# A change to a kernel

A Trainium2 kernel in Tile for eight cores. Each change is traced through the code before it is run; then its result is given, and at the end why.

## The inputs

From the reference program:

~~~python
kernel_name = 'mk_macaron_d1_jaxref_r4_767e16'
_drawn_inputs = setup_float32
def setup_float32(seed: int=0):
    np.random.seed(seed)
    _w = jnp.asarray
    def _L0_attn_setup():
        import jax, jax.numpy as jnp
        import numpy as np
        EMBED = 256
        HEADS = 16
        key = jax.random.key(0)
        ks = jax.random.split(key, 6)
        N, S = (1, 1024)
        half = EMBED // 2
        x = jax.random.normal(ks[0], (N, S, EMBED), dtype=jnp.float32)
        Wq = jax.random.normal(ks[1], (half, half), dtype=jnp.float32) * 0.02
        Wk = jax.random.normal(ks[2], (half, half), dtype=jnp.float32) * 0.02
        Wv = jax.random.normal(ks[3], (half, half), dtype=jnp.float32) * 0.02
        Wo = jax.random.normal(ks[4], (EMBED, half), dtype=jnp.float32) * 0.02
        bo = jnp.zeros((EMBED,), dtype=jnp.float32)
        return {'x': x, 'Wq': Wq, 'Wk': Wk, 'Wv': Wv, 'Wo': Wo, 'bo': bo}
    _L0_attn_in = _L0_attn_setup()
    def _L0_ffn_setup():
        import jax, jax.numpy as jnp
        import numpy as np
        B, N, D = (4, 512, 256)
        SPARSITY = 0.01
        key = jax.random.key(0)
        k1, k2, k3 = jax.random.split(key, 3)
        x = jax.random.normal(k1, (B, N, D), dtype=jnp.float32)
        spatial = jax.random.normal(k2, (D, D), dtype=jnp.float32) * 0.02
        freq = jnp.fft.fft(spatial, axis=-1)
        k = int(D * SPARSITY)
        mag = jnp.abs(freq)
        kth = jax.lax.top_k(mag, k)[0][:, -1:]
        w_sparse = jnp.where(mag >= kth, freq, 0.0 + 0j)
        bias = jax.random.normal(k3, (D,), dtype=jnp.float32) * 0.01
        return {'x': x, 'w_freq_real': jnp.real(w_sparse).astype(jnp.float32), 'w_freq_imag': jnp.imag(w_sparse).astype(jnp.float32), 'bias': bias}
    _L0_ffn_in = _L0_ffn_setup()
    _d = {'L0_attn_x': _L0_attn_in['x'], 'L0_attn_Wq': _L0_attn_in['Wq'], 'L0_attn_Wk': _L0_attn_in['Wk'], 'L0_attn_Wv': _L0_attn_in['Wv'], 'L0_attn_Wo': _L0_attn_in['Wo'], 'L0_attn_bo': _L0_attn_in['bo'], 'L0_ffn_w_freq_real': _L0_ffn_in['w_freq_real'], 'L0_ffn_w_freq_imag': _L0_ffn_in['w_freq_imag'], 'L0_ffn_bias': _L0_ffn_in['bias']}
    _x0 = _d['L0_attn_x']
    _d['L0_attn_x'] = jax.random.normal(jax.random.fold_in(jax.random.key(0), 1), (8, 512, 256), dtype=_x0.dtype)
    del _x0
    return _d
def setup_float32(seed=0):
    import zlib
    import numpy as np
    out = dict(_drawn_inputs(seed))
    spreads = {'L0_attn_bo': (0.0, 0.1)}
    factors = {'L0_attn_Wq': 8.0,
     'L0_attn_Wk': 8.0,
     'L0_attn_Wv': 8.0,
     'L0_attn_Wo': 8.0,
     'L0_ffn_bias': 6.884}
    for name, (base, spread) in spreads.items():
        noise = np.random.default_rng([zlib.crc32(name.encode()), seed]).standard_normal(out[name].shape)
        drawn = base * np.exp(spread * noise) if base else spread * noise
        out[name] = jnp.asarray(drawn.astype(out[name].dtype))
    for name, factor in factors.items():
        out[name] = (out[name] * factor).astype(out[name].dtype)
    return out
def setup_inputs():
    return {k: jnp.asarray(v).astype(jnp.bfloat16) for k, v in setup_float32(0).items()}
~~~

## The kernel

This version passes the check below.

~~~python
import numpy as np
import ml_dtypes
import concourse.bass as bass
import concourse.tile as tile
from concourse import mybir
BF = mybir.dt.bfloat16
F32 = mybir.dt.float32
ALU = mybir.AluOpType
ACTF = mybir.ActivationFunctionType
PSUM = bass.MemoryType.PSUM
S, D, HD = 512, 256, 128
EPS = 1e-5
BANK = 2048
SAFE_LO, SAFE_HI = 2.0**-90, 2.0**90
def input_shard_spec():
    return {"L0_attn_x": (("core_a", "core_b", "hbm"), None, None)}
def _dft_table():
    n = np.arange(256)
    th = 2.0 * np.pi * ((n[:128, None] * n[None, :]) % 256) / 256.0
    c, s = np.cos(th), np.sin(th)
    cz = c.copy()
    cz[0] = 0.0
    (ce, co), (se, so), (ze, zo) = ((m[:, 0::2], m[:, 1::2]) for m in (c, s, cz))
    return np.concatenate([ce, se, -ce, co, so, -co, -so, ze, zo], axis=1).astype(ml_dtypes.bfloat16)
def _small_table():
    p = np.arange(128)
    diags = [np.diag(((p % 32) // 8 == j).astype(np.float64)) for j in range(4)]
    rows = np.zeros((128, 256))
    rows[0, :] = 0.5
    rows[1, 128:] = 1.0
    first = np.zeros((128, 256))
    first[0, :] = 1.0
    return np.concatenate([np.eye(128), rows, first] + diags, axis=1).astype(ml_dtypes.bfloat16)
def kernel(tc, ins, outs):
    nc = tc.nc
    x_in, out = ins["L0_attn_x"], outs[0]
    dft = nc.inline_tensor(_dft_table(), "dft_table")
    small = nc.inline_tensor(_small_table(), "small_table")
    head_rows = nc.inline_tensor(np.repeat(np.eye(16), 8, axis=0).astype(np.float32), "head_rows")
    groups = [list(range(8))]
    ET = mybir.EngineType
    with (
        tc.sbuf_pool(name="const", bufs=1) as cp,
        tc.sbuf_pool(name="work", bufs=1) as wp,
        tc.sbuf_pool(name="ptiles", bufs=10) as pp,
        tc.sbuf_pool(name="tail", bufs=2) as tp,
        tc.sbuf_pool(name="exact", bufs=1) as xp,
        tc.tile_pool(name="psum", bufs=1, space=PSUM) as ps,
        tc.manual_schedule(engines={ET.PE, ET.Activation, ET.DVE, ET.Pool}),
    ):
        def bank(name, b, shape, dtype=F32):
            return ps.tile(shape, dtype, name=name, offset=b * BANK)
        nc.scalar.preload_act_table_set("natural_log_exp_and_others")
        cs = cp.tile([128, 9, 128], BF, name="cs")
        w = [cp.tile([128, 2, D], BF, name=f"w{i}") for i in range(2)]
        xs = [cp.tile([128, 2, D], BF, name=f"xs{h}") for h in range(2)]
        sm = cp.tile([128, 1152], BF, name="sm")
        rows = cp.tile([128, D], BF, name="rows")
        warm = cp.tile([128, 512], BF, name="warm")
        nc.vector.memset(warm[:], 0.0)
        nc.vector.memset(rows[:], 0.0)
        xv = x_in[0].rearrange("(t p) d -> p t d", p=128)
        dfv = dft.rearrange("p (b c) -> p b c", c=128)
        nc.sync.dma_start(out=w[0][:], in_=ins["L0_ffn_w_freq_real"].rearrange("(t p) o -> p t o", p=128))
        nc.scalar.dma_start(out=w[1][:], in_=ins["L0_ffn_w_freq_imag"].rearrange("(t p) o -> p t o", p=128))
        nc.sync.dma_start(out=cs[:, 0:3, :], in_=dfv[:, 0:3, :])
        nc.scalar.dma_start(out=cs[:, 3:6, :], in_=dfv[:, 3:6, :])
        nc.sync.dma_start(out=xs[0][:], in_=xv[:, 0:2, :])
        nc.scalar.dma_start(out=sm[:, 0:640], in_=small[:, 0:640])
        nc.scalar.dma_start(out=xs[1][:], in_=xv[:, 2:4, :])
        nc.sync.dma_start(out=cs[:, 6:9, :], in_=dfv[:, 6:9, :])
        nc.gpsimd.dma_start(out=rows[0:1, :], in_=ins["L0_ffn_bias"][None, :])
        nc.gpsimd.dma_start(out=rows[1:2, :], in_=ins["L0_attn_bo"][None, :])
        wqkv = cp.tile([128, 3, HD], BF, name="wqkv")
        for i, n in enumerate(["L0_attn_Wq", "L0_attn_Wk", "L0_attn_Wv"]):
            nc.gpsimd.dma_start(out=wqkv[:, i, :], in_=ins[n][:, :])
        bo_c = cp.tile([128, 2], BF, name="bo_c")
        nc.gpsimd.dma_start(out=bo_c[:], in_=ins["L0_attn_bo"].rearrange("(t p) -> p t", p=128))
        nc.sync.dma_start(out=sm[:, 640:1152], in_=small[:, 640:1152])
        wo = cp.tile([128, 2, HD], BF, name="wo")
        nc.sync.dma_start(out=wo[:], in_=ins["L0_attn_Wo"].rearrange("(t p) h -> p t h", p=128))
        bias_b = cp.tile([128, D], BF, name="bias_b")
        nc.sync.dma_start(out=bias_b[:], in_=ins["L0_ffn_bias"][None, :].to_broadcast((128, D)))
        ident = sm[:, 0:128]
        selectors = (sm[:, 128:256], sm[:, 256:384])
        first_row = sm[:, 384:640]
        diags = sm[:, 640:1152]
        eps_t = cp.tile([128, 1], F32, name="eps_t")
        nc.vector.memset(eps_t[:], EPS)
        nhalf = cp.tile([128, 2], F32, name="nhalf")
        nc.vector.memset(nhalf[:], -0.5)
        off = cp.tile([128, 128], BF, name="off")
        off_last = cp.tile([128, 64], BF, name="off_last")
        ones = cp.tile([128, 128], BF, name="ones")
        nc.vector.memset(ones[:], 1.0)
        mean = cp.tile([128, 128], BF, name="mean")
        nc.vector.memset(mean[:], 1.0 / 256)
        rowc = cp.tile([128, D], BF, name="rowc")
        nc.vector.memset(rowc[:], 0.0)
        vm = [cp.tile([128, 4, 2, HD], BF, name=f"vm{i}") for i in range(2)]
        om = cp.tile([128, 4, HD], BF, name="om")
        for i in range(2):
            nc.vector.memset(vm[i][:], 0.0)
        nc.vector.memset(om[:], 0.0)
        for j in range(4):
            nc.vector.memset(om[:, j, :].rearrange("p (c e) -> p c e", e=32)[:, :, 8 * j : 8 * j + 8], 1.0)
        hb = cp.tile([128, D], F32, name="hb")
        z1 = [wp.tile([128, D], BF, name=f"z1_{t}") for t in range(4)]
        z1t = [wp.tile([128, 2, 256], BF, name=f"z1t{h}") for h in range(2)]
        mm_w = [wp.tile([128, D], BF, name=f"mm_w{i}") for i in range(2)]
        womat = wp.tile([128, 2 * D], BF, name="womat")
        womat_c = wp.tile([128, D], BF, name="womat_c")
        means = wp.tile([128, 2], F32, name="means")
        nmean = cp.tile([128, 128], BF, name="nmean")
        nc.gpsimd.memset(nmean[:], -1.0 / 256)
        wqm = wp.tile([128, 512], BF, name="wqm")
        wkvt = wp.tile([128, 2, HD], BF, name="wkvt")
        mmc = [wp.tile([128, D], BF, name=f"mmc{i}") for i in range(2)]
        fold = [[wp.tile([128, D], BF, name=f"fold{i}{e}") for e in range(2)] for i in range(2)]
        xc = [wp.tile([128, D], BF, name=f"xc{t}") for t in range(4)]
        sq = [wp.tile([128, 2, 128], BF, name=f"sq{t}") for t in range(2)] + [wp.tile([128, 2, 256], BF, name="sq2")]
        rsb = [wp.tile([128, 128], F32, name=f"rsb{i}") for i in range(2)]
        bo_f = cp.tile([128, 2], F32, name="bo_f")
        xtb = [wp.tile([128, 2, 256], BF, name=f"xtb{h}") for h in range(2)]
        ones_f = cp.tile([128, 128], F32, name="ones_f")
        nc.gpsimd.memset(ones_f[:], 1.0)
        pks0 = wp.tile([128, 128], F32, name="pks0")
        ve2 = wp.tile([128, 2], F32, name="ve2")
        rs2 = wp.tile([128, 2], F32, name="rs2")
        diag2 = [wp.tile([128, 128], F32, name=f"diag2{n}") for n in range(2)]
        negm = wp.tile([1, 1], F32, name="negm")
        m256 = cp.tile([1, 128], F32, name="m256")
        nc.gpsimd.memset(m256[:], -256.0)
        rmf = wp.tile([128, 3], F32, name="rmf")
        rm = wp.tile([128, 2], BF, name="rm")
        xm = wp.tile([128, 4], F32, name="xm")
        junk0 = wp.tile([1, D], BF, name="junk0")
        at = [wp.tile([128, 512], BF, name=f"at{i}") for i in range(2)]
        x1ct = wp.tile([128, 2, S], BF, name="x1ct")
        z2t = [wp.tile([128, n], BF, name=f"z2t_{i}") for i, n in enumerate((128, 128, 256))]
        kt_s = [wp.tile([128, n], BF, name=f"kt_{i}") for i, n in enumerate((128, 128, 256))]
        qm = [wp.tile([128, 4, 128], BF, name=f"qm{b}") for b in range(4)]
        mv1 = [wp.tile([128, 2, 2], F32, name=f"mv1_{h}") for h in range(2)]
        rs1 = [wp.tile([128, 2], F32, name=f"rs1_{h}") for h in range(2)]
        def z2t_of(t):
            return z2t[t][:] if t < 2 else z2t[2][:, (t - 2) * 128 : (t - 1) * 128]
        def k_of(t):
            return kt_s[t][:] if t < 2 else kt_s[2][:, (t - 2) * 128 : (t - 1) * 128]
        def rstd(dst, var, on_act=True):
            if on_act:
                nc.scalar.activation(dst, var, ACTF.Ln, bias=eps_t[0 : dst.shape[0], :])
                nc.scalar.activation(dst, dst, ACTF.Exp, scale=-0.5)
            else:
                nc.gpsimd.tensor_scalar(out=dst, in0=var, scalar1=EPS, scalar2=1.0, op0=ALU.add, op1=ALU.mult)
                nc.gpsimd.tensor_tensor(out=dst, in0=dst, in1=nhalf[0 : dst.shape[0], 0 : dst.shape[1]], op=ALU.pow)
        def stats(dst, src, name):
            st = wp.tile([128, 6], F32, name=name)
            nc.vector.bn_stats(out=st[:], in_=src)
            return lambda: nc.vector.bn_aggr(out=dst, in_=st[:])
        def xhat(t):
            h, n = divmod(t, 2)
            nc.vector.tensor_scalar(
                out=z1[t][:], in0=xs[h][:, n, :], scalar1=mv1[h][:, n, 0:1], scalar2=rs1[h][:, n : n + 1],
                op0=ALU.subtract, op1=ALU.mult,
            )
        def mm(out_, lhsT, rhs, start, stop, **kw):
            nc.tensor.matmul(out_, lhsT=lhsT, rhs=rhs, start=start, stop=stop, skip_group_check=True, **kw)
        wps = bank("wps", 7, [128, 512])
        for _ in range(6):
            mm(wps[:], warm[:, 0:128], warm[:], True, True)
        for i in range(2):
            nc.vector.memset(w[i][0:1, 0, :], 0.0)
            for e, op in enumerate((ALU.add, ALU.subtract)):
                nc.vector.tensor_tensor(out=fold[i][e][:], in0=w[i][:, 0, :], in1=w[i][:, 1, :], op=op)
        nc.scalar.activation(junk0[:], rows[0:1, :], ACTF.Copy, scale=-1.0 / 256, accum_out=negm[:])
        nc.scalar.activation(rowc[0:1, :], rows[0:1, :], ACTF.Identity, bias=negm[:])
        pa = [bank(f"pa{i}", i, [128, 2, 256]) for i in range(2)]
        for e in range(2):
            for ot in range(2):
                mm(pa[ot][:, e, :], fold[0][e][:, ot * 128 : ot * 128 + 128], cs[:, 3 * e : 3 * e + 2, :], e == 0, False)
        for ot in range(2):
            for e in range(2):
                mm(
                    pa[ot][:, e, :], fold[1][e][:, ot * 128 : ot * 128 + 128], cs[:, 3 * e + 1 : 3 * e + 3, :],
                    False, True,
                )
        ph = bank("ph", 2, [128, 256])
        mm(ph[:], warm[:, 0:128], warm[:, 0:256], True, True)
        def ln1_stats(t):
            h, n = divmod(t, 2)
            return stats(mv1[h][:, n, :], xs[h][:, n, :], f"st1_{t}")
        def xcentred(t):
            h, n = divmod(t, 2)
            nc.gpsimd.tensor_scalar(
                out=xc[t][:], in0=xs[h][:, n, :], scalar1=mv1[h][:, n, 0:1], scalar2=1.0, op0=ALU.subtract, op1=ALU.mult
            )
        natural = [
            (at[ot][:].rearrange("p (c m t) -> p t c m", c=2, t=2), pa[ot][:].rearrange("p t (c m) -> p t c m", c=2))
            for ot in range(2)
        ]
        def natural_copy(eng, ot, c):
            eng(out=natural[ot][0][:, :, c], in_=natural[ot][1][:, :, c])
        for ag in [ln1_stats(0), ln1_stats(1)]:
            ag()
        natural_copy(nc.scalar.copy, 0, 1)
        natural_copy(nc.scalar.copy, 0, 0)
        rstd(rs1[0][:], mv1[0][:, :, 1])
        natural_copy(nc.vector.tensor_copy, 1, 0)
        natural_copy(nc.vector.tensor_copy, 1, 1)
        xcentred(0)
        xcentred(1)
        nc.gpsimd.tensor_copy(out=bo_f[:], in_=bo_c[:])
        xhat(0)
        xhat(1)
        def z1_transpose(h):
            for n in range(2):
                pt = bank(f"pt{h}{n}", (3, 0, 5, 4)[2 * h + n], [128, 2, 128], BF)
                for dt in range(2):
                    nc.tensor.transpose(pt[:, dt, :], z1[2 * h + n][:, dt * 128 : dt * 128 + 128], ident)
                yield z1t[h][:, :, n * 128 : n * 128 + 128], pt[:]
        xt = {}
        def xt_part(i, b, pre=(0, 1), main=True):
            tiles = [(0,), (1,), (2, 3)][i]
            h, cn = tiles[0] // 2, 128 * len(tiles)
            c0 = tiles[0] % 2 * 128
            if 0 in pre:
                xt[i] = bank(f"xt{i}", b, [128, 2, cn])
            for dt in pre:
                mm(xt[i][:, dt, :], rowc[:, dt * 128 : dt * 128 + 128], sm[:, 128 : 128 + cn], dt == 0, False)
                for m, t in enumerate(tiles):
                    mm(xt[i][:, dt, m * 128 : m * 128 + 128], xc[t][:, dt * 128 : dt * 128 + 128], ident, False, False)
            for kt in range(2 if main else 0):
                for dt in range(2):
                    mm(
                        xt[i][:, dt, :], mmc[kt][:, dt * 128 : dt * 128 + 128], z1t[h][:, kt, c0 : c0 + cn],
                        False, kt == 1,
                    )
        def transposed_weight(i, b):
            pw = bank(f"pw{i}", b, [128, HD], BF)
            nc.tensor.transpose(pw[:], wqkv[:, 1 + i, :], ident)
            return lambda: nc.vector.tensor_copy(out=wkvt[:, i, :], in_=pw[:])
        pm = [bank(f"pm{i}", 4 + i, [128, D]) for i in range(2)]
        rhs2 = {(0, 0): cs[:, 7:9, :], (0, 1): cs[:, 1:5:3, :], (1, 0): cs[:, 0:6:5, :], (1, 1): cs[:, 1:7:5, :]}
        for n, (ot, ri) in enumerate([(0, 1), (0, 0), (1, 0), (1, 1)]):
            for jt in range(2):
                lo = ri * 256 + jt * 128
                mm(pm[jt][:], at[ot][:, lo : lo + 128], rhs2[ot, ri], n == 0, n == 3)
            if n == 0:
                transposed_weight(0, 2)()
        for n, z1c in enumerate(z1_transpose(0)):
            if n == 0:
                nc.vector.tensor_copy(out=z1c[0], in_=z1c[1])
                xt_part(0, 6, main=False)
        ag1 = [ln1_stats(2)]
        nc.vector.tensor_copy(out=z1c[0], in_=z1c[1])
        ag1.append(ln1_stats(3))
        def m_evac(dst, jt, on_act):
            o_ = dst[jt][:].rearrange("p (m t) -> p t m", t=2)
            i_ = pm[jt][:].rearrange("p (t m) -> p t m", t=2)
            if on_act:
                nc.scalar.mul(out=o_, in_=i_, mul=0.5 / 256)
            else:
                nc.vector.tensor_scalar(out=o_, in0=i_, scalar1=0.5 / 256, scalar2=None, op0=ALU.mult)
        m_evac(mmc, 0, True)
        m_evac(mmc, 1, True)
        pwq = bank("pwq", 2, [128, 512])
        xt_part(0, 6, pre=())
        mm(pwq[:], wqkv[:, 0, :], diags, True, True)
        wv_copy = transposed_weight(1, 1)
        nc.scalar.activation(sq[0][:], xt[0][:], ACTF.Square)
        nc.scalar.copy(out=wqm[:], in_=pwq[:])
        for ag in ag1:
            ag()
        nc.vector.tensor_copy(out=xtb[0][:, 0, 0:128], in_=xt[0][:, 0, :])
        wv_copy()
        xt_part(1, 7, main=False)
        xt_part(1, 7, pre=())
        pvar = bank("pvar", 3, [128, 128])
        for dt in range(2):
            mm(pvar[:], mean[:], sq[0][:, dt, :], dt == 0, dt == 1)
        nc.vector.tensor_copy(out=xtb[0][:, :, 128:], in_=xt[1][:])
        nc.vector.tensor_tensor(out=sq[1][:], in0=xtb[0][:, :, 128:], in1=xtb[0][:, :, 128:], op=ALU.mult)
        rstd(rs1[1][:], mv1[1][:, :, 1], False)
        pq = [bank(f"pq0_{i}", 1 + i, [128, 2, 128]) for i in range(2)]
        pk = bank("pk0", 0, [128, 128])
        mm(pk[:], wkvt[:, 0, :], xtb[0][:, 0, 0:128], True, True)
        for i in range(2):
            for j in range(2):
                jj = 2 * i + j
                mm(pq[i][:, j, :], wqm[:, jj * 128 : jj * 128 + 128], xtb[0][:, 0, 0:128], j == 0, True)
        for jt in range(2):
            mm(pm[jt][:], at[0][:, jt * 128 : jt * 128 + 128], first_row, False, True)
        nc.scalar.activation(rsb[0][:], pvar[:], ACTF.Ln, bias=eps_t[:])
        nc.scalar.copy(out=pks0[:], in_=pk[:])
        nc.scalar.activation(rsb[0][:], rsb[0][:], ACTF.Exp, scale=-0.5)
        m_evac(mm_w, 0, True)
        pvar1 = bank("pvar1", 7, [128, 128])
        for dt in range(2):
            mm(pvar1[:], mean[:], sq[1][:, dt, :], dt == 0, dt == 1)
        nc.gpsimd.tensor_tensor(out=kt_s[0][:], in0=pks0[:], in1=rsb[0][:], op=ALU.mult)
        pk1 = bank("pk1", 4, [128, 128])
        mm(pk1[:], wkvt[:, 0, :], xtb[0][:, 0, 128:], True, True)
        for i in range(2):
            nc.vector.tensor_tensor(
                out=qm[0][:, 2 * i : 2 * i + 2, :], in0=pq[i][:],
                in1=rsb[0][:].unsqueeze(1).to_broadcast((128, 2, 128)), op=ALU.mult,
            )
        xcentred(2)
        xcentred(3)
        nc.scalar.copy(out=xtb[0][:, 1, 0:128], in_=xt[0][:, 1, :])
        nc.scalar.activation(rsb[1][:], pvar1[:], ACTF.Ln, bias=eps_t[:])
        nc.scalar.activation(rsb[1][:], rsb[1][:], ACTF.Exp, scale=-0.5)
        xhat(2)
        xhat(3)
        m_evac(mm_w, 1, False)
        nc.vector.tensor_tensor(out=kt_s[1][:], in0=pk1[:], in1=rsb[1][:], op=ALU.mult)
        for i in (1, 0):
            nc.gpsimd.tensor_tensor(
                out=z2t[i][:], in0=xtb[0][:, 0, i * 128 : i * 128 + 128], in1=rsb[i][:], op=ALU.mult
            )
        groups_av = [(b, [k], b * 128, 128) for b, k in ((0, 0), (0, 1), (1, 0), (1, 1), (0, 2), (0, 3), (1, 2), (1, 3))]
        groups_av += [(2, [k], 256, 128) for k in range(4)] + [(3, [k], 384, 128) for k in range(2)]
        groups_av += [(3, [2, 3], q0, 64) for q0 in (448, 384)]
        sizes = [2] * 5 + [3] * 16 + [2] * 3
        first_bank = [0, 2, 0, 4, 0] + [3, 0] * 8 + [4, 0, 2]
        units = [range(sum(sizes[:u]), sum(sizes[: u + 1])) for u in range(len(sizes))]
        pts = {}
        last_e = []
        def emit_last_e():
            e = ps.tile([128, 4, 512], F32, name="e_last", offset=first_bank[-2] * BANK)
            b, kts, q0, qn = groups_av[-1]
            for n, kt in enumerate(kts):
                for c in range(4):
                    rsl = slice(32 * c, 32 * c + 32)
                    mm(
                        e[:, c, n * 256 : n * 256 + 256].rearrange("p (j q) -> p j q", j=4), k_of(kt)[rsl, :],
                        qm[b][rsl, :, q0 % 128 : q0 % 128 + qn], n == 0, True,
                    )
            last_e.append(e)
        def last_exp(lo, j0, js):
            p = pp.tile([128, 3, 512], BF, name="p", tag="p")
            pv = p[:, 0:2, :].rearrange("p a b -> p (a b)")[:, 0 : 4 * js * 64].rearrange("p (c f) -> p c f", c=4)
            nc.scalar.activation(pv, last_e[0][:, :, lo : lo + js * 64], ACTF.Exp, scale=0.25)
            for c in range(4):
                for j in range(js):
                    pts[60 + c, lo // 256, j0 + j] = pv[:, c, j * 64 : j * 64 + 64]
        def emit_e(u):
            nb = sizes[u]
            e = ps.tile([128, nb, 512], F32, name=f"e{u}", offset=first_bank[u] * BANK)
            for jh in range(2 if u == 0 else 0):
                for i, sb in enumerate(units[u]):
                    rsl = slice(32 * sb, 32 * sb + 32)
                    mm(
                        e[:, i, jh * 256 : jh * 256 + 256].rearrange("p (j q) -> p j q", j=2), kt_s[0][rsl, :],
                        qm[0][rsl, 2 * jh : 2 * jh + 2, :], jh == 0, True,
                    )
            for i, sb in enumerate(units[u] if u else ()):
                b, kts, q0, qn = groups_av[sb // 4]
                rsl = slice(32 * (sb % 4), 32 * (sb % 4) + 32)
                for n, kt in enumerate(kts):
                    mm(
                        e[:, i, n * 4 * qn : (n + 1) * 4 * qn].rearrange("p (j q) -> p j q", j=4), k_of(kt)[rsl, :],
                        qm[q0 // 128][rsl, :, q0 % 128 : q0 % 128 + qn], n == 0, True,
                    )
            p = pp.tile([128, 3, 512], BF, name="p", tag="p")
            nc.scalar.activation(p[:, 0:nb, :], e[:], ACTF.Exp, scale=0.25)
            for i, sb in enumerate(units[u]):
                _, kts, _, qn = groups_av[sb // 4]
                for n in range(len(kts)):
                    for j in range(4):
                        pts[sb, n, j] = p[:, i, (n * 4 + j) * qn : (n * 4 + j + 1) * qn]
        def emit_av(g, od, pieces=(0, 1), heads=range(4), start=False):
            b, kts, q0, qn = groups_av[g]
            c0 = q0 % 128
            for n, kt in enumerate(kts):
                if n not in pieces:
                    continue
                for j in heads:
                    for kind in range(2):
                        for c in range(4):
                            csl = slice(32 * c, 32 * c + 32)
                            lhsT = vm[kt // 2][:, j, kt % 2, csl] if kind == 0 else om[:, j, csl]
                            mm(
                                od[csl, kind, c0 : c0 + qn], lhsT, pts[4 * g + c, n, j],
                                (start or b > 1 and kt == 0) and j == 0 and kind == 0, True, tile_position=(0, csl.start),
                            )
        def busy(od, n, start=False):
            for _ in range(n):
                mm(od, warm[:, 0:128], warm[:, 0:256], start, True)
        emit_e(0)
        emit_e(1)
        xt_part(2, 6, main=False)
        for o_, i_ in list(z1_transpose(1)):
            nc.vector.tensor_copy(out=o_, in_=i_)
        def values(i, b, more):
            pv_all = bank(f"pv{i}", b, [128, 262])
            pv = pv_all[:, 0:256].rearrange("p (t c) -> p t c", t=2)
            for t in range(2):
                mm(pv[:, t, :], z2t_of(2 * i + t), wkvt[:, 1, :], t == 0, True)
            rest = more(pv_all[:, 256:])
            for j in range(4):
                nc.vector.tensor_copy(
                    out=vm[i][:, j, :, :].rearrange("p t (c e) -> p (t c) e", e=32)[:, :, 8 * j : 8 * j + 8],
                    in_=pv.rearrange("p t (c e) -> p (t c) e", e=32)[:, :, 8 * j : 8 * j + 8],
                )
            rest()
        def with_bo(h):
            for dt in range(2):
                nc.gpsimd.tensor_scalar(
                    out=x1ct[:, dt, h * 256 : h * 256 + 256], in0=xtb[h][:, dt, :], scalar1=bo_f[:, dt : dt + 1],
                    scalar2=1.0, op0=ALU.add, op1=ALU.mult,
                )
        def queries(b, bk):
            pq_ = bank(f"pq{b}", bk, [128, 4, 128])
            for j in range(4):
                mm(pq_[:, j, :], wqm[:, j * 128 : j * 128 + 128], z2t_of(b), j == 0, True)
            nc.vector.tensor_copy(out=qm[b][:], in_=pq_[:])
        queries(1, 7)
        emit_e(2)
        emit_e(3)
        xt_part(2, 6, pre=())
        nc.vector.tensor_copy(out=xtb[1][:], in_=xt[2][:])
        nc.vector.tensor_tensor(out=sq[2][:], in0=xtb[1][:], in1=xtb[1][:], op=ALU.mult)
        pwm = bank("pwm", 7, [128, 2 * D])
        for et in range(2):
            mm(pwm[:, et * 128 : et * 128 + 128], wo[:, et, :], ident, et == 0, True)
        for et in range(2):
            mm(pwm[:, D:], wo[:, et, :], mm_w[et][:], False, et == 1)
        emit_e(4)
        pkv = bank("pkv", 6, [128, 512])
        mm(pkv[:, 258:], warm[:, 0:128], warm[:, 0:254], True, True)
        pks = wp.tile([128, 256], F32, name="pks")
        mm(pkv[:, 0:256], wkvt[:, 0, :], xtb[1][:, 0, :], False, True)
        def second_half_3():
            pv = pkv[:, 256:258]
            for n in range(2):
                for dt in range(2):
                    mm(pv[:, n : n + 1], sq[2][:, dt, n * 128 : n * 128 + 128], mean[:, 0:1], False, dt == 1)
            nc.vector.tensor_scalar(out=ve2[:], in0=pv, scalar1=EPS, scalar2=None, op0=ALU.add)
            nc.gpsimd.tensor_tensor(out=rs2[:], in0=ve2[:], in1=nhalf[:], op=ALU.pow)
        def diagonals():
            for n in range(2):
                nc.vector.tensor_scalar(
                    out=diag2[n][:], in0=ident, scalar1=rs2[:, n : n + 1], scalar2=None, op0=ALU.mult
                )
        def second_half_4():
            prs = bank("prs", 7, [128, 256])
            for n in range(2):
                mm(prs[:, n * 128 : n * 128 + 128], ones_f[:], diag2[n][:], n == 0, True)
            for n in range(2):
                c = slice(n * 128, n * 128 + 128)
                nc.vector.tensor_tensor(out=kt_s[2][:, c], in0=pks[:, c], in1=prs[:, c], op=ALU.mult)
            nc.vector.tensor_tensor(out=z2t[2][:], in0=xtb[1][:, 0, :], in1=prs[:], op=ALU.mult)
        def norm(b, od, c0=0, qn=128, final=False):
            src_d, src_o = od[:, 1, c0 : c0 + qn], od[:, 0, c0 : c0 + qn]
            if not final:
                ods = tp.tile([128, 2, qn], F32, name="ods", tag=f"ods{qn}")
                nc.vector.tensor_copy(out=ods[:], in_=od[:, :, c0 : c0 + qn])
                src_d, src_o = ods[:, 1, :], ods[:, 0, :]
            rd = tp.tile([128, qn], F32, name="rd", tag=f"rd{qn}")
            nc.vector.reciprocal(out=rd[:], in_=src_d)
            att = tp.tile([128, qn], BF, name="att", tag=f"att{qn}")
            nc.vector.tensor_mul(out=att[:], in0=src_o, in1=rd[:])
            clamped = tp.tile([128, qn], F32, name="clamped", tag=f"clamped{qn}")
            nc.gpsimd.tensor_scalar(
                out=clamped[:], in0=rd[:], scalar1=SAFE_LO, scalar2=SAFE_HI, op0=ALU.max, op1=ALU.min
            )
            to = off_last[:] if final else off[:, 0:qn] if b == 0 else clamped[:]
            nc.gpsimd.tensor_tensor(out=to, in0=rd[:], in1=clamped[:], op=ALU.subtract)
            if b > 0 and not final:
                nc.gpsimd.tensor_tensor(out=off[:, 0:qn], in0=off[:, 0:qn], in1=clamped[:], op=ALU.add)
            return att
        pxs = {}
        def x1_rows(t, px, q0=0, qn=128, **kw):
            lo = t * 128 + q0
            for dt in range(2):
                mm(px[0][:, dt * 128 : dt * 128 + 128], x1ct[:, dt, lo : lo + qn], ident, dt == 0, False, **kw)
                mm(px[1], x1ct[:, dt, lo : lo + qn], mm_w[dt][:], False, False, **kw)
        last = 3
        def new_px(i, bk):
            both = bank(f"px{i}", bk, [128, 2, D])
            pxs[i] = [both[:, n, :] for n in range(2)]
            if i < last:
                x1_rows(i, pxs[i])
            else:
                lo = 64 * (4 - i)
                pxs[i] = [p[lo : lo + 64] for p in pxs[i]]
                x1_rows(last, pxs[i], lo, 64, **place(lo))
        def tail_tiles(i):
            return [tp.tile([128, n], F32, name=f"{k}3", tag=f"{k}3") for k, n in (("st", 6), ("mv", 2), ("rs", 1), ("x2h", D))]
        def finish_a(i, att):
            for n in range(2):
                mm(pxs[i][n], att[:], womat[:, n * D : (n + 1) * D], False, True)
            st3, mv3, rs3, x2h = tail_tiles(i)
            nc.vector.bn_stats(out=st3[:], in_=pxs[i][0])
            nc.vector.bn_aggr(out=mv3[:], in_=st3[:])
            rstd(rs3[:], mv3[:, 1:2], False)
            nc.vector.scalar_tensor_tensor(
                out=x2h[:], in0=pxs[i][0], scalar=xm[:, i : i + 1], in1=hb[:], op0=ALU.add, op1=ALU.add
            )
            return i, slice(0, 128), pxs[i][1], rs3, x2h
        def new_var(i, bk):
            lo = 64 * (4 - i)
            pxs[i].append(bank(f"pc{i}", bk, [128, D])[lo : lo + 64])
            for dt in range(2):
                lhsT = x1ct[:, dt, last * 128 + lo : last * 128 + lo + 64]
                mm(pxs[i][2][:, dt * 128 : dt * 128 + 128], lhsT, ident, dt == 0, False, **place(lo))
        def finish_half(i, att):
            lo = 64 * (4 - i)
            r = slice(lo, lo + 64)
            px0, px1, pc = pxs[i]
            for dst, rhs in ((pc, womat_c[:]), (px0, womat[:, 0:D]), (px1, womat[:, D:])):
                mm(dst, att[:], rhs, False, True, **place(lo))
            junk, ssum, rs3, x2h = (
                tp.tile([128, n], F32, name=f"h{k}", tag=f"h{k}") for k, n in (("jk", D), ("ss", 1), ("rs", 1), ("x2", D))
            )
            nc.scalar.activation(junk[r], pc, ACTF.Square, bias=means[r, 1:2], accum_out=ssum[r])
            nc.scalar.activation(rs3[r], ssum[r], ACTF.Ln, scale=1.0 / D, bias=eps_t[r])
            nc.scalar.activation(rs3[r], rs3[r], ACTF.Exp, scale=-0.5)
            def residual():
                nc.vector.scalar_tensor_tensor(
                    out=x2h[r], in0=px0, scalar=xm[r, last : last + 1], in1=hb[r], op0=ALU.add, op1=ALU.add
                )
                return i, r, px1, rs3, x2h
            return residual
        def place(lo):
            return {"tile_position": (0, lo)} if lo else {}
        evs = [wp.tile([128, 8, D + 2 * (i == 4)], BF, name=f"ev{i}") for i in range(5)]
        obs = [wp.tile([128, D + 2 * (i == 4)], BF, name=f"ob{i}") for i in range(5)]
        def send(i, rows_):
            ev, ob = evs[i], obs[i]
            step = 32 if i > 1 else 128
            for n, lo in enumerate(range(rows_.start, rows_.stop, step)):
                r = slice(lo, lo + step)
                sem = cc.sems[(0, 1, 2, 6, 8)[i] + n]
                inc = cc.remote_dma_broadcast_einops(ev[r], ob[r], remote_sem=sem, repeat="R p f -> S p R f")
                cc.wait_inc(sem, inc, acquire=[ev[r]])
                queue = nc.sync
                q0 = min(i, last) * 128 + lo
                queue.dma_start(out=out[:, q0 : q0 + step, :].rearrange("r p d -> p r d"), in_=ev[r, :, 0:D])
        def core_flag():
            pf = bank("pf", 3, [128, 192])
            junk = wp.tile([128, 192], BF, name="junk")
            mm(pf[:, 0:128], ones[:], off[:], True, True)
            mm(pf[:, 128:192], ones[:], off_last[:], False, True)
            nc.scalar.activation(junk[0:64], pf[0:64], ACTF.Identity, accum_out=obs[4][0:64, D : D + 2].bitcast(F32))
        def finish_b(i, r, px1, rs3, x2h):
            if i == 4:
                core_flag()
            nc.vector.scalar_tensor_tensor(
                out=obs[i][r, 0:D], in0=px1, scalar=rs3[r], in1=x2h[r], op0=ALU.mult, op1=ALU.add
            )
            send(i, r)
        def exchange(src, dst, repeat):
            with tc.collective(replica_groups=groups, shared_outs=[dst[:]], sems=1) as cc:
                (recv,) = cc.sems
                inc = cc.remote_dma_broadcast_einops(dst[:], src[:], remote_sem=recv, repeat=repeat)
                cc.wait_inc(recv, inc, acquire=[dst[:]])
        def exact():
            hm = xp.tile([128, 16], F32, name="hm")
            xob = xp.tile([128, 4, D], BF, name="xob")
            xev = xp.tile([128, 8, 4, D], BF, name="xev")
            nc.sync.dma_start(out=hm[:], in_=head_rows[:, :])
            qa = xp.tile([128, 4, 128], BF, name="qa")
            ka = xp.tile([128, S], BF, name="ka")
            vx = xp.tile([128, 4, HD], BF, name="vx")
            acc = xp.tile([128, 4, 128], F32, name="acc")
            qh = xp.tile([128, 4, 128], BF, name="qh")
            for i, (k0, kn) in enumerate(((0, 128), (128, 128), (256, 256))):
                nc.scalar.copy(out=ka[:, k0 : k0 + kn], in_=kt_s[i][:])
            nc.gpsimd.memset(acc[:], 0.0)
            for i in range(2):
                vi = vx[:, 2 * i : 2 * i + 2, :]
                nc.gpsimd.tensor_tensor(out=vi, in0=vm[i][:, 0, :, :], in1=vm[i][:, 1, :, :], op=ALU.add)
                for j in (2, 3):
                    nc.gpsimd.tensor_tensor(out=vi, in0=vi, in1=vm[i][:, j, :, :], op=ALU.add)
            for b in range(4):
                nc.gpsimd.tensor_tensor(out=qa[:, b, :], in0=qm[b][:, 0, :], in1=qm[b][:, 1, :], op=ALU.add)
                for j in (2, 3):
                    nc.gpsimd.tensor_tensor(out=qa[:, b, :], in0=qa[:, b, :], in1=qm[b][:, j, :], op=ALU.add)
            with tc.For_i(0, 16) as h:
                rows_h = hm[:, bass.ds(h, 1)]
                nc.vector.tensor_scalar(out=qh[:], in0=qa[:], scalar1=rows_h, scalar2=None, op0=ALU.mult)
                for b in range(4):
                    e = bank(f"xe{b}", b % 2, [128, S])
                    mm(e[:], qh[:, b, :], ka[:], True, True)
                    top = xp.tile([128, 1], F32, name=f"top{b}")
                    den = xp.tile([128, 1], F32, name=f"den{b}")
                    pe = xp.tile([128, S], F32, name=f"pe{b}")
                    pn = xp.tile([128, S], BF, name=f"pn{b}")
                    pnt = xp.tile([128, 4, 128], BF, name=f"pnt{b}")
                    nc.vector.tensor_reduce(out=top[:], in_=e[:], op=ALU.max, axis=mybir.AxisListType.X)
                    nc.vector.tensor_scalar(out=top[:], in0=top[:], scalar1=-0.25, scalar2=None, op0=ALU.mult)
                    nc.scalar.activation(pe[:], e[:], ACTF.Exp, bias=top[:], scale=0.25, accum_out=den[:])
                    nc.vector.reciprocal(out=den[:], in_=den[:])
                    nc.vector.tensor_scalar(out=pn[:], in0=pe[:], scalar1=den[:], scalar2=None, op0=ALU.mult)
                    pt_ = bank(f"xt{b}", 2 + b % 2, [128, 4, 128], BF)
                    for kt in range(4):
                        nc.tensor.transpose(pt_[:, kt, :], pn[:, kt * 128 : kt * 128 + 128], ident)
                    nc.vector.tensor_copy(out=pnt[:], in_=pt_[:])
                    po = bank(f"xo{b}", 4 + b % 2, [128, 128])
                    for kt in range(4):
                        mm(po[:], vx[:, kt, :], pnt[:, kt, :], kt == 0, kt == 3)
                    nc.vector.scalar_tensor_tensor(
                        out=acc[:, b, :], in0=po[:], scalar=rows_h, in1=acc[:, b, :], op0=ALU.mult, op1=ALU.add
                    )
            for b in range(4):
                att = xp.tile([128, 128], BF, name=f"xatt{b}")
                nc.vector.tensor_copy(out=att[:], in_=acc[:, b, :])
                px = bank(f"xpx{b}", 7, [128, 2, D])
                x1_rows(b, [px[:, i, :] for i in range(2)])
                for i in range(2):
                    mm(px[:, i, :], att[:], womat[:, i * D : (i + 1) * D], False, True)
                st = xp.tile([128, 6], F32, name=f"xst{b}")
                mv = xp.tile([128, 2], F32, name=f"xmv{b}")
                rs = xp.tile([128, 1], F32, name=f"xrs{b}")
                x2h = xp.tile([128, D], F32, name=f"xx2h{b}")
                nc.vector.bn_stats(out=st[:], in_=px[:, 0, :])
                nc.vector.bn_aggr(out=mv[:], in_=st[:])
                rstd(rs[:], mv[:, 1:2])
                nc.vector.scalar_tensor_tensor(
                    out=x2h[:], in0=px[:, 0, :], scalar=xm[:, b : b + 1], in1=hb[:], op0=ALU.add, op1=ALU.add
                )
                nc.vector.scalar_tensor_tensor(
                    out=xob[:, b, :], in0=px[:, 1, :], scalar=rs[:], in1=x2h[:], op0=ALU.mult, op1=ALU.add
                )
            exchange(xob, xev, "R p b f -> S p R b f")
            for b in range(4):
                nc.sync.dma_start(
                    out=out[:, b * 128 : b * 128 + 128, :].rearrange("r p d -> p r d"), in_=xev[:, :, b, :]
                )
        def half_of_bias():
            nc.gpsimd.tensor_scalar(out=hb[:], in0=bias_b[:], scalar1=0.5, scalar2=0.0, op0=ALU.mult, op1=ALU.add)
        def matrix_means(pv):
            for dt in range(2):
                mm(pv[:, dt : dt + 1], at[0][:, dt * 128 : dt * 128 + 128], first_row[:, 0:1], False, True)
            mm(pv[:, 2:3], m256[:], negm[:], False, True)
            def evac():
                nc.vector.tensor_scalar(out=rmf[:], in0=pv[:, 0:3], scalar1=0.5 / 256, scalar2=None, op0=ALU.mult)
                nc.gpsimd.tensor_copy(out=rm[:], in_=rmf[:, 0:2])
            return evac
        def row_means(pv):
            for t in range(4):
                h, n = divmod(t, 2)
                for dt in range(2):
                    mm(pv[:, t : t + 1], z1t[h][:, dt, n * 128 : n * 128 + 128], rm[:, dt : dt + 1], False, dt == 1)
            for et in range(2):
                mm(pv[:, 4:5], wo[:, et, :], mean[:, 0:1], False, et == 1)
                mm(pv[:, 5:6], nmean[:], bo_c[:, et : et + 1], False, et == 1)
            def evac():
                nc.vector.tensor_copy(out=means[:], in_=pv[:, 4:6])
                for h in range(2):
                    nc.vector.scalar_tensor_tensor(
                        out=xm[:, 2 * h : 2 * h + 2], in0=pv[:, 2 * h : 2 * h + 2], scalar=rmf[:, 2:3],
                        in1=mv1[h][:, :, 0], op0=ALU.add, op1=ALU.add,
                    )
            return evac
        for _ in range(2):
            mm(pkv[:, 258:], warm[:, 0:128], warm[:, 0:254], False, True)
        second_half_3()
        nc.vector.tensor_copy(out=pks[:], in_=pkv[:, 0:256])
        nc.vector.tensor_copy(out=womat[:], in_=pwm[:])
        def centred_rows():
            nmw = wp.tile([128, 1], F32, name="nmw")
            nc.gpsimd.tensor_scalar(
                out=nmw[:], in0=means[:, 0:1], scalar1=-1.0, scalar2=0.0, op0=ALU.mult, op1=ALU.add
            )
            nc.gpsimd.tensor_scalar(
                out=womat_c[:], in0=womat[:, 0:D], scalar1=nmw[:], scalar2=1.0, op0=ALU.add, op1=ALU.mult
            )
        od01 = bank("od01", 6, [128, 2, 2, 128])
        diagonals()
        emit_e(5)
        values(0, 6, matrix_means)
        emit_e(6)
        second_half_4()
        with tc.collective(replica_groups=groups, shared_outs=[ev[:] for ev in evs], sems=10) as cc:
            emit_e(7)
            emit_av(0, od01[:, 0], start=True)
            half_of_bias()
            emit_e(8)
            emit_av(1, od01[:, 0])
            with_bo(0)
            emit_e(9)
            emit_av(2, od01[:, 1])
            values(1, 7, row_means)
            emit_e(10)
            with_bo(1)
            emit_av(3, od01[:, 1])
            queries(2, 7)
            emit_e(11)
            emit_av(4, od01[:, 0])
            queries(3, 7)
            emit_e(12)
            emit_av(5, od01[:, 0])
            centred_rows()
            att0 = norm(0, od01[:, 0])
            emit_e(13)
            emit_av(6, od01[:, 1])
            new_px(0, 7)
            emit_e(14)
            half = finish_a(0, att0)
            emit_av(7, od01[:, 1])
            att1 = norm(1, od01[:, 1])
            finish_b(*half)
            emit_e(15)
            od2 = bank("od2", 6, [128, 2, 128])
            emit_e(16)
            emit_av(8, od2)
            emit_av(9, od2)
            emit_e(17)
            new_px(1, 7)
            half = finish_a(1, att1)
            emit_e(18)
            emit_av(10, od2)
            emit_e(19)
            finish_b(*half)
            emit_av(11, od2)
            att2 = norm(2, od2)
            new_px(2, 7)
            emit_e(20)
            od3 = bank("od3", 6, [128, 2, 128])
            emit_av(12, od3)
            emit_e(21)
            half = finish_a(2, att2)
            emit_last_e()
            last_exp(0, 0, 4)
            last_exp(256, 0, 2)
            last_exp(384, 2, 2)
            emit_av(13, od3)
            finish_b(*half)
            emit_av(14, od3)
            att3 = norm(3, od3, 64, 64)
            new_px(3, 4)
            new_px(4, 5)
            emit_av(15, od3, (0,))
            emit_av(15, od3, (1,), (0, 1))
            new_var(3, 7)
            emit_av(15, od3, (1,), (2, 3))
            half3 = finish_half(3, att3)
            new_var(4, 2)
            att4 = norm(3, od3, 0, 64, True)
            half3 = half3()
            half4 = finish_half(4, att4)
            finish_b(*half3)
            finish_b(*half4())
        flag = wp.tile([1, 1], F32, name="flag")
        nc.vector.tensor_reduce(
            out=flag[:], in_=evs[4][0:1, :, D : D + 2].bitcast(F32), op=ALU.add, axis=mybir.AxisListType.XY
        )
        unsafe = nc.values_load(
            flag[:].bitcast(mybir.dt.int32), skip_runtime_bounds_check_because="only compared with zero"
        )
        with tc.If(unsafe != 0, preferred_fallthrough_block=False):
            exact()
~~~

## The check

Each version is built for the chip and then run in the instruction-level simulator with its race detector on. The run must end, and the outputs must be finite and agree with the reference within bounds. A version can fail by a data race, a semaphore race, a deadlock, NaN or inf, wrong values, a read of memory that it has not written, or a refusal by the build. The simulator fills memory that was never written with NaN and refuses most reads of bytes that still belong to an earlier tile. Tile gives a tile its slot at its first write; tiles of one tag take their slots in the order in which the code first writes them, while other ready work may be reordered; a deadlock over slots is found when the kernel is built. The race detector takes semaphore waits and drains, with what follows from them, as order. Queue order serves between TensorE's matmuls and transposes, except in the row-tile case below; on another engine it does not order a compute instruction's write after an earlier compute instruction's read, whatever the distance. It also counts as data races, when nothing orders them, two engines on one PSUM bank and 32-partition quadrant, reads included; two matmuls from different row tiles of one tiling mode into one bank and quadrant; and two Pool instructions in which different Q7 cores both read or both write the same 16 partitions, the cores being counted from each operand's start partition. A wait on an engine's compute instruction covers its earlier compute instructions. Most reads of SBUF or PSUM bytes last written under another tensor's name are refused, padding included.

## Change 1, to the kernel above

~~~diff
--- before.py
+++ after.py
@@ -121,10 +121,13 @@
         sq = [wp.tile([128, 2, 128], BF, name=f"sq{t}") for t in range(2)] + [wp.tile([128, 2, 256], BF, name="sq2")]
         rsb = [wp.tile([128, 128], F32, name=f"rsb{i}") for i in range(2)]
         bo_f = cp.tile([128, 2], F32, name="bo_f")
+        nm1 = [wp.tile([128, 2], F32, name=f"nm1_{h}") for h in range(2)]
         xtb = [wp.tile([128, 2, 256], BF, name=f"xtb{h}") for h in range(2)]
         ones_f = cp.tile([128, 128], F32, name="ones_f")
         nc.gpsimd.memset(ones_f[:], 1.0)
         pks0 = wp.tile([128, 128], F32, name="pks0")
+        pqs = wp.tile([128, 2, 128], BF, name="pqs")
+        rsb0 = wp.tile([128, 128], BF, name="rsb0_bf")
         ve2 = wp.tile([128, 2], F32, name="ve2")
         rs2 = wp.tile([128, 2], F32, name="rs2")
         diag2 = [wp.tile([128, 128], F32, name=f"diag2{n}") for n in range(2)]
@@ -189,10 +192,12 @@
         def ln1_stats(t):
             h, n = divmod(t, 2)
             return stats(mv1[h][:, n, :], xs[h][:, n, :], f"st1_{t}")
+        def ln1_neg(h):
+            nc.vector.tensor_scalar(out=nm1[h][:], in0=mv1[h][:, :, 0], scalar1=-1.0, scalar2=None, op0=ALU.mult)
         def xcentred(t):
             h, n = divmod(t, 2)
             nc.gpsimd.tensor_scalar(
-                out=xc[t][:], in0=xs[h][:, n, :], scalar1=mv1[h][:, n, 0:1], scalar2=1.0, op0=ALU.subtract, op1=ALU.mult
+                out=xc[t][:], in0=xs[h][:, n, :], scalar1=nm1[h][:, n : n + 1], scalar2=1.0, op0=ALU.add, op1=ALU.mult
             )
         natural = [
             (at[ot][:].rearrange("p (c m t) -> p t c m", c=2, t=2), pa[ot][:].rearrange("p t (c m) -> p t c m", c=2))
@@ -203,6 +208,7 @@
         for ag in [ln1_stats(0), ln1_stats(1)]:
             ag()
         natural_copy(nc.scalar.copy, 0, 1)
+        ln1_neg(0)
         natural_copy(nc.scalar.copy, 0, 0)
         rstd(rs1[0][:], mv1[0][:, :, 1])
         natural_copy(nc.vector.tensor_copy, 1, 0)
@@ -280,6 +286,7 @@
             mm(pvar[:], mean[:], sq[0][:, dt, :], dt == 0, dt == 1)
         nc.vector.tensor_copy(out=xtb[0][:, :, 128:], in_=xt[1][:])
         nc.vector.tensor_tensor(out=sq[1][:], in0=xtb[0][:, :, 128:], in1=xtb[0][:, :, 128:], op=ALU.mult)
+        ln1_neg(1)
         rstd(rs1[1][:], mv1[1][:, :, 1], False)
         pq = [bank(f"pq0_{i}", 1 + i, [128, 2, 128]) for i in range(2)]
         pk = bank("pk0", 0, [128, 128])
@@ -292,31 +299,32 @@
             mm(pm[jt][:], at[0][:, jt * 128 : jt * 128 + 128], first_row, False, True)
         nc.scalar.activation(rsb[0][:], pvar[:], ACTF.Ln, bias=eps_t[:])
         nc.scalar.copy(out=pks0[:], in_=pk[:])
-        nc.scalar.activation(rsb[0][:], rsb[0][:], ACTF.Exp, scale=-0.5)
-        m_evac(mm_w, 0, True)
-        pvar1 = bank("pvar1", 7, [128, 128])
+        nc.scalar.activation(rsb0[:], rsb[0][:], ACTF.Exp, scale=-0.5)
+        nc.scalar.copy(out=pqs[:], in_=pq[1][:])
+        pvar1 = bank("pvar1", 7, [128, 2, 128])
+        pk1 = pvar1[:, 1, :]
         for dt in range(2):
-            mm(pvar1[:], mean[:], sq[1][:, dt, :], dt == 0, dt == 1)
-        nc.gpsimd.tensor_tensor(out=kt_s[0][:], in0=pks0[:], in1=rsb[0][:], op=ALU.mult)
-        pk1 = bank("pk1", 4, [128, 128])
-        mm(pk1[:], wkvt[:, 0, :], xtb[0][:, 0, 128:], True, True)
-        for i in range(2):
+            mm(pvar1[:, 0, :], mean[:], sq[1][:, dt, :], dt == 0, dt == 1)
+        mm(pk1, wkvt[:, 0, :], xtb[0][:, 0, 128:], False, True)
+        nc.gpsimd.tensor_tensor(out=kt_s[0][:], in0=pks0[:], in1=rsb0[:], op=ALU.mult)
+        for i, src in enumerate((pq[0], pqs)):
             nc.vector.tensor_tensor(
-                out=qm[0][:, 2 * i : 2 * i + 2, :], in0=pq[i][:],
-                in1=rsb[0][:].unsqueeze(1).to_broadcast((128, 2, 128)), op=ALU.mult,
+                out=qm[0][:, 2 * i : 2 * i + 2, :], in0=src[:],
+                in1=rsb0[:].unsqueeze(1).to_broadcast((128, 2, 128)), op=ALU.mult,
             )
         xcentred(2)
         xcentred(3)
         nc.scalar.copy(out=xtb[0][:, 1, 0:128], in_=xt[0][:, 1, :])
-        nc.scalar.activation(rsb[1][:], pvar1[:], ACTF.Ln, bias=eps_t[:])
+        nc.scalar.activation(rsb[1][:], pvar1[:, 0, :], ACTF.Ln, bias=eps_t[:])
         nc.scalar.activation(rsb[1][:], rsb[1][:], ACTF.Exp, scale=-0.5)
         xhat(2)
         xhat(3)
+        nc.vector.tensor_tensor(out=kt_s[1][:], in0=pk1, in1=rsb[1][:], op=ALU.mult)
         m_evac(mm_w, 1, False)
-        nc.vector.tensor_tensor(out=kt_s[1][:], in0=pk1[:], in1=rsb[1][:], op=ALU.mult)
+        m_evac(mm_w, 0, False)
         for i in (1, 0):
             nc.gpsimd.tensor_tensor(
-                out=z2t[i][:], in0=xtb[0][:, 0, i * 128 : i * 128 + 128], in1=rsb[i][:], op=ALU.mult
+                out=z2t[i][:], in0=xtb[0][:, 0, i * 128 : i * 128 + 128], in1=(rsb0, rsb[1])[i][:], op=ALU.mult
             )
         groups_av = [(b, [k], b * 128, 128) for b, k in ((0, 0), (0, 1), (1, 0), (1, 1), (0, 2), (0, 3), (1, 2), (1, 3))]
         groups_av += [(2, [k], 256, 128) for k in range(4)] + [(3, [k], 384, 128) for k in range(2)]
~~~

### Trace

1. The hunks in order.
 - Declarations: `nm1` (two [128, 2] F32), `pqs` ([128, 2, 128] BF), `rsb0` ([128, 128] BF, named `rsb0_bf`).
 - `ln1_neg(h)` is defined, and `xcentred` now adds `nm1` where it subtracted the mean.
 - `ln1_neg(0)` is called after the first Activation natural copy.
 - `ln1_neg(1)` is called after the `sq[1]` product.
 - The Exp for tile 0 writes `rsb0`. `pq[1]` (bank 2) is copied to `pqs` by ScalarE. `m_evac(mm_w, 0, True)` leaves ScalarE.
 - `pvar1` grows to [128, 2, 128] in bank 7, and `pk1` becomes its second half, leaving bank 4. `kt_s[0]`, `qm[0]` and `z2t[0]` read `rsb0`. `kt_s[1]` moves ahead of the `mm_w` evacuations, both of which now run on VectorE.

2. `nm1`: is every column written before `xcentred` reads it? `nm1[h][:]` is [128, 2], and `mv1[h][:, :, 0]` is [128, 2] with element step 2. For h=0 both `bn_aggr` closures run in `for ag in [ln1_stats(0), ln1_stats(1)]: ag()`, before `ln1_neg(0)`; `xcentred(0)` and `xcentred(1)` come later and read columns 0 and 1. For h=1 the aggregates run in `for ag in ag1: ag()`, which precedes `ln1_neg(1)`; `xcentred(2)` and `xcentred(3)` follow. The VectorE read-after-write on `mv1` and the VectorE-to-Pool edge on `nm1` go through tracked tiles, so they receive semaphores. In value, x + (-mean) equals x - mean.

3. Is the Pool instruction legal? It takes a [128, 1] F32 pointer with `ALU.add`, then an immediate 1.0 with `ALU.mult`. `with_bo` uses the same form with `bo_f`. All its operands start at partition 0, so Pool core k stays on partitions 16k to 16k+15 and no two cores share a group.

4. Names: `rsb[0]` already carries the name `rsb0`. Does the new tile share its tag, and so its single slot? Its name is `rsb0_bf`, a different string; only the Python variable is called `rsb0`. `pqs` differs from `pks`, `pks0` and `pq0_1`. Growth is 512 + 256 bytes plus two small tiles per partition, under 1 KiB.

5. Who still reads `rsb[0]` expecting the reciprocal root? After Ln it holds the logarithm. Its former readers were `kt_s[0]`, both `qm[0]` products and `z2t[0]`. The first now has `in1=rsb0[:]`, the second `rsb0[:].unsqueeze(1)`, and the third `(rsb0, rsb[1])[i]`: i=1 gives `rsb[1]` and i=0 gives `rsb0`. The later `exact()` reads only `kt_s` and `qm`. No stale reader remains.

6. Bank 7 accumulation bits. `xt[1]` held the bank earlier. `mm(pvar1[:, 0, :], ..., dt == 0, dt == 1)` with dt=0 carries the start flag. The Trainium skill's PSUM page says that clears the bits of the whole 2 KiB bank on the written quadrants; M=128 means all four. dt=1 adds on columns 0 to 127. Then `mm(pk1, ..., False, True)` addresses columns 128 to 255, where the bits are clear: it overwrites. Neither the stale `xt[1]` values nor the warm-up product are added. TensorE matmuls complete in program order, so the clear cannot come after `pk1`.

7. Could `pvar1` overwrite `xt[1]` while it is being read? The only reader of `xt[1]` is the VectorE copy into `xtb[0][:, :, 128:]`. `sq[1]` is made from that copy on VectorE, and the first `pvar1` matmul reads `sq[1]`. A wait for that product covers the earlier copy, so the data dependency itself orders the bank.

8. Bank collision inside bank 7: can ScalarE read `pvar1[:, 0, :]` while TensorE writes `pk1`? All three matmuls are issued before the Ln in code order, and `pk1` is a view of the same tensor. Same-bank accesses of two engines within one tensor are serialized, so the Ln waits through the third matmul. For VectorE reading `pk1` against ScalarE's Ln, `kt_s[1]` also needs `rsb[1]` from the Exp, which follows that Ln on ScalarE. A wait on the Exp covers it. The next bank 7 user is `queries(1, 7)`, which waits on the reader of `pk1`.

9. Banks 4 and 5 after the move. `pm[0]` is no longer followed by `pk1` in bank 4. `first_row` matmuls finish `pm`, then VectorE evacuates `pm[1]` and `pm[0]`. The next writers are `z1_transpose(1)`: indices 2 and 3 of `(3, 0, 5, 4)` give banks 5 and 4. These come after both evacuations in code, so each transpose waits for its read. `mm_w[0]` and `mm_w[1]` are written before the `pwm` matmuls read them. ScalarE no longer touches either `pm` here.

10. Banks 1 and 2. `pq[0]` is read by VectorE and `pq[1]` by ScalarE, so each has one reader engine in its own bank. `emit_e(0)` takes banks 0 and 1: it needs `qm[0]`, made after the `pq[0]` read, and `kt_s[0]`, made from `pks0`. `emit_e(1)` takes banks 2 and 3, whose readers are the `pqs` copy and `Ln(pvar)`. `qm[0]`'s second half depends on `pqs`, and the first score matmuls with jh=1 already need it. Both banks are drained.

11. Is a cycle possible in the fixed orders? ScalarE runs Ln, `pks0`, Exp, `pqs`, the `xtb` copy, Ln, Exp. Its needs are `pvar`, `pk`, `pq[1]`, then `pk1`. TensorE issues these without needing the later ScalarE results: `pvar1` needs `sq[1]`, made on VectorE before `ln1_neg(1)`. VectorE's `qm[0]` needs `rsb0` and `pqs`; `xhat(2)` needs Pool's `pow`, which precedes Pool's `kt_s[0]`. `kt_s[1]` needs the last Exp, which needs nothing after `xhat(3)`. There is no loop.

12. Operand and rounding rules. The `qm` products read one PSUM tensor (i=0) or two SBUF tensors starting at partition 0 (i=1), so no quadrant mismatch arises. Mixed F32 and BF inputs already occur in the `z2t` product. No accumulator writes to BF. Rounding `rsb0` and half of tile 0's raw queries to BF adds a relative error near 2^-9 before results that are BF anyway. That touches logits and values of 128 of 512 tokens, not the `mm_w` residual path. It is comparable to roundings already in place.

13. Weighing: no fault was followed to a failure. The riskiest new access is `pk1` sharing bank 7 with `pvar1`. The start flag at dt=0 followed by `mm(pk1, ..., False, True)` closes its value, and the single tensor with `rsb[1]` in `kt_s[1]` closes its ordering. The remaining doubt is the rounding of `rsb0` and `pqs` against an unprinted tolerance. The expectation is that the version passes.

Verdict before the run: it passes the check (chance of passing: 90 in 100).

### Result

The version passed the check.

## Why change 1 passed

A near version deadlocked:

~~~text
concourse.bass_interp.DeadlockException: Deadlock detected!
Tile rsb0_206 (needed by I-353, InstActivation from kernel.py::297) is waiting for a slot of tag 'rsb0' (without tag= or offset=, a tile's tag is its name) of pool 'work' (bufs=1); all of that tag's slots are held by rsb0_197.
If the tiles on a line above must be live at the same time, raise bufs= for their tag or give some of them another tag.
Core 0, ins I-354, InstTensorCopy from kernel.py::298 deadlocked waiting for instruction I-353, InstActivation from kernel.py::297 to start in instruction I-354
[cut]
~~~

From that version to this one:

~~~diff
--- before.py
+++ after.py
@@ -122,4 +122,5 @@
         rsb = [wp.tile([128, 128], F32, name=f"rsb{i}") for i in range(2)]
         bo_f = cp.tile([128, 2], F32, name="bo_f")
+        nm1 = [wp.tile([128, 2], F32, name=f"nm1_{h}") for h in range(2)]
         xtb = [wp.tile([128, 2, 256], BF, name=f"xtb{h}") for h in range(2)]
         ones_f = cp.tile([128, 128], F32, name="ones_f")
@@ -127,5 +128,5 @@
         pks0 = wp.tile([128, 128], F32, name="pks0")
         pqs = wp.tile([128, 2, 128], BF, name="pqs")
-        rsb0 = wp.tile([128, 128], BF, name="rsb0")
+        rsb0 = wp.tile([128, 128], BF, name="rsb0_bf")
         ve2 = wp.tile([128, 2], F32, name="ve2")
         rs2 = wp.tile([128, 2], F32, name="rs2")
@@ -192,8 +193,10 @@
             h, n = divmod(t, 2)
             return stats(mv1[h][:, n, :], xs[h][:, n, :], f"st1_{t}")
+        def ln1_neg(h):
+            nc.vector.tensor_scalar(out=nm1[h][:], in0=mv1[h][:, :, 0], scalar1=-1.0, scalar2=None, op0=ALU.mult)
         def xcentred(t):
             h, n = divmod(t, 2)
             nc.gpsimd.tensor_scalar(
-                out=xc[t][:], in0=xs[h][:, n, :], scalar1=mv1[h][:, n, 0:1], scalar2=1.0, op0=ALU.subtract, op1=ALU.mult
+                out=xc[t][:], in0=xs[h][:, n, :], scalar1=nm1[h][:, n : n + 1], scalar2=1.0, op0=ALU.add, op1=ALU.mult
             )
         natural = [
@@ -206,4 +209,5 @@
             ag()
         natural_copy(nc.scalar.copy, 0, 1)
+        ln1_neg(0)
         natural_copy(nc.scalar.copy, 0, 0)
         rstd(rs1[0][:], mv1[0][:, :, 1])
@@ -283,4 +287,5 @@
         nc.vector.tensor_copy(out=xtb[0][:, :, 128:], in_=xt[1][:])
         nc.vector.tensor_tensor(out=sq[1][:], in0=xtb[0][:, :, 128:], in1=xtb[0][:, :, 128:], op=ALU.mult)
+        ln1_neg(1)
         rstd(rs1[1][:], mv1[1][:, :, 1], False)
         pq = [bank(f"pq0_{i}", 1 + i, [128, 2, 128]) for i in range(2)]
~~~

The easiest place to break was the name of the new BF tile. Without `tag=` or `offset=`, a tile's tag is its name, and pool `work` has `bufs=1`. The list `rsb = [wp.tile([128, 128], F32, name=f"rsb{i}") for i in range(2)]` already makes a tile named `rsb0`.

In the near version the new tile was also `name="rsb0"`, so two tiles shared one slot. The Ln into `rsb[0][:]` takes that slot first. The next Exp, `nc.scalar.activation(rsb0[:], rsb[0][:], ACTF.Exp, scale=-0.5)`, must read the old tile while first writing the new one. The old tile cannot be released before its reader runs, and the reader cannot start without a slot. The message names exactly this: `rsb0_206`, needed by I-353, an InstActivation, waits for the slot held by `rsb0_197`; I-354, an InstTensorCopy, waits behind it, which fits the `pqs` copy.

In this version `name="rsb0_bf"` gives the tile a tag and slot of its own, so the Exp can read one and write the other. The rule comes from the message, and the code supplies the two names. The `nm1` lines also differ, but the message points to none of them.

On a chip. No chip run of this version is shown, and a pass in the simulator leaves that open.

The trace in hindsight. Step 4 decided it: it asked whether the new tile shares the tag of `rsb[0]` and closed that with `rsb0_bf`. Step 5 then showed that no former reader of the root is left on the logarithm; only the Exp reads it. Its sentence that `exact()` "reads only `kt_s` and `qm`" is false: `exact()` also reads `vm`, `womat`, `x1ct`, `mm_w`, `xm` and `hb`, though never `rsb[0]`, so the conclusion stands.

Step 6 says of the stale contents "Neither the stale `xt[1]` values nor the warm-up product are added", which holds, since the start flag clears the bank's written bits, so the first write to each column overwrites.

Step 10 says "`emit_e(1)` takes banks 2 and 3, whose readers are the `pqs` copy and `Ln(pvar)`", which is true of the tiles that held those banks last. Earlier holders, such as `pwq` in bank 2 and `pt00` in bank 3, had their readers before that.

Step 12 is too narrow where it says that the rounding "touches logits and values of 128 of 512 tokens": `kt_s[0]` is a key tile for all four query tiles in `groups_av`, so the logits of all 512 queries against those 128 keys carry it.

The pass settles step 13's doubt about rounding `rsb0` and `pqs` for these inputs.

To carry over. When a change adds a tile to a pool with `bufs=1` and no `tag=`, compare its name string, f-string expansions included, with every other name in that pool, above all where one instruction reads the old tile and first writes the new one.
